# A change to a kernel

A Trainium2 kernel in raw Bass. Each change is traced through the code before it is run; then its result is given, and at the end why.

## The inputs

From the reference program:

~~~python
kernel_name = 'mk_gnn_ffn_d2_gnn_r32_5ab20e'
~~~

The reference program's inputs, by name, type and shape:

~~~text
x: float32 [3125, 256]
src: int32 [50000]
dst: int32 [50000]
edge_attr_5: float32 [50000, 5]
edge_weight: float32 [50000]
node_type_19: int32 [3125]
L0_gnn_eps: float32 [1]
L0_gnn_w1: float32 [256, 256]
L0_gnn_b1: float32 [256]
L0_gnn_w2: float32 [256, 256]
L0_gnn_b2: float32 [256]
L0_ffn_gate_w: float32 [256, 8]
L0_ffn_gate_b: float32 [8]
L0_ffn_w1: float32 [8, 256, 1024]
L0_ffn_b1: float32 [8, 1024]
L0_ffn_w2: float32 [8, 1024, 256]
L0_ffn_b2: float32 [8, 256]
L1_gnn_Wk: float32 [19, 256, 192]
L1_gnn_bk: float32 [19, 192]
L1_gnn_Wq: float32 [19, 256, 192]
L1_gnn_bq: float32 [19, 192]
L1_gnn_Wv: float32 [19, 256, 192]
L1_gnn_bv: float32 [19, 192]
L1_gnn_Wa: float32 [19, 512, 256]
L1_gnn_ba: float32 [19, 256]
L1_gnn_gamma: float32 [19, 256]
L1_gnn_beta: float32 [19, 256]
L1_gnn_w_time: float32 [32]
L1_gnn_b_time: float32 [32]
L1_ffn_W_fx: float32 [256, 512]
L1_ffn_b_fx: float32 [512]
L1_ffn_W_x: float32 [256, 512]
L1_ffn_b_x: float32 [512]
L1_ffn_W_slice: float32 [64, 64]
L1_ffn_b_slice: float32 [64]
L1_ffn_W_q: float32 [64, 64]
L1_ffn_W_k: float32 [64, 64]
L1_ffn_W_v: float32 [64, 64]
L1_ffn_W_out: float32 [512, 256]
L1_ffn_b_out: float32 [256]
L1_ffn_temperature: float32 [1, 8, 1, 1]
~~~

## The kernel

This version passes the check below. Parts that the changes do not touch are left out, as marked.

~~~python
from contextlib import ExitStack
import concourse.bass as bass
from concourse import mybir
ALU = mybir.AluOpType
ACT = mybir.ActivationFunctionType
AX = mybir.AxisListType
F32 = mybir.dt.float32
BF16 = mybir.dt.bfloat16
I32 = mybir.dt.int32
U32 = mybir.dt.uint32
ds = bass.ds
P = 128
# ... lines 13 to 18 left out
NB = 416
U = 4
SL = 4
NG = NB // U
# ... lines 23 to 25 left out
PROJ, TD, H1, DK = 192, 32, 4, 56
KV = 2 * PROJ
ROW = KV + 3 * TD
SROW = D + H1
# ... lines 30 to 36 left out
BIG = 2.0 ** 100
# ... lines 38 to 40 left out
def build(nc, A, out):
    ctx = ExitStack()
    with ctx:
        ctx.enter_context(nc.allow_non_contiguous_dma(reason="small tables of biases and types"))
        sems = {}
        def sem(name):
            if name not in sems:
                sems[name] = ctx.enter_context(nc.semaphore(name))
            return sems[name]
# ... lines 50 to 54 left out
        kv_tab = dram("kv_tab", NT * P, KV)
# ... lines 56 to 61 left out
        typ_kvq = dram("typ_kvq", TT * P, KV + DK)
        typ_y = dram("typ_y", TT * P, D)
        X = sb("X", [P, NT, D])
        XN = sb("XN", [P, NT, D])
        BIGR = sb("BIGR", [P, NT * (SROW + D)])
        ACC = BIGR[:, 0:NT * SROW].rearrange("p (t c) -> p t c", c=SROW)
        AGG = BIGR[:, NT * SROW:].rearrange("p (t c) -> p t c", c=D)
        AR = sb("AR", [P, 15600])
        QS = sb("QS", [P, NT, DK])
        M = sb("M", [P, NT, H1])
        META = [sb("META0", [P, NB, 4]), sb("META1", [P, NB, 4])]
        ident = sb("ident", [P, P])
        identb = sb("identb", [P, P], BF16)
# ... lines 75 to 77 left out
        iotaz = sb("iotaz", [P, P])
        pcol = sb("pcol", [P, 1])
        valid = sb("valid", [P, NT])
        win = [sb("win0", [1, NB], I32), sb("win1", [1, NB], I32)]
        slot_e = [sb("slot_e0", [P, EC], I32), sb("slot_e1", [P, EC], I32)]
# ... lines 83 to 85 left out
        slot_m = sb("slot_m", [P, NT], I32)
        rowof_m = sb("rowof_m", [P, NT], I32)
        gate_p = sb("gate_p", [P, NT])
        slot_t = sb("slot_t", [P, NT], I32)
        rowof_t = sb("rowof_t", [P, NT], I32)
        ttype = sb("ttype", [1, TT], I32)
        def ar(off, *shape, dt=F32):
            n = 1
            for k in shape:
                n *= k
            v = AR[:, off:off + n]
            if dt is not F32:
                v = AR[:, off:off + (n // 2 if dt is BF16 else n)].bitcast(dt)
            if len(shape) == 2:
                v = v.rearrange("p (a b) -> p a b", b=shape[1])
            if len(shape) == 3:
                v = v.rearrange("p (a b c) -> p a b c", b=shape[1], c=shape[2])
            return v
        PS = [ctx.enter_context(nc.psum_tensor(f"ps{k}", [P, 512], F32)) for k in range(8)]
        ids = [ar(0, EC, dt=I32), ar(400, EC, dt=I32)]
# ... lines 106 to 111 left out
        hi_i = ar(15200, EC, dt=I32)
        rk = sb("rk", [P, 5, 32])
        rk_i = sb("rk_i", [P, 32], I32)
        tmpf = BIGR[:, 10400:10816]
        jrow = BIGR[0:1, 12000:12416]
        wt_row = sb("wt_row", [P, 2, TD])
        Z0, Z1 = ar(5200, CC * 3, TD), ar(6160, CC * 3, TD)
        RD = [[ar(7200 + 2560 * s + 1280 * o, CC, REC) for o in range(2)] for s in range(2)]
        scst = [[sb(f"scst{s}{o}", [P, CC], I32) for o in range(2)] for s in range(2)]
# ... lines 121 to 127 left out
        def bc(ap, shape):
            return ap.to_broadcast(shape)
        def ln_vector(ve, tag):
            for t in range(NT):
                ve.bn_stats(bst[:, t % 2, :], X[:, t, :])
# ... lines 133 to 138 left out
            for t in range(NT):
                ve.tensor_scalar(XN[:, t, :], X[:, t, :], mv[:, t, 0:1], rs[:, 3, t:t + 1],
                                 ALU.subtract, ALU.mult).then_inc(sem("xn"), 1)
# ... lines 142 to 156 left out
        def consts_pool(pool):
            pool.memset(ident[:, :], 0.0)
# ... lines 159 to 161 left out
            pool.iota(iotaz[:, :], [[1, P]], base=0, channel_multiplier=0, allow_small_or_imprecise_dtypes=True)
            pool.iota(pcol[:, :], [[0, 1]], base=0, channel_multiplier=1, allow_small_or_imprecise_dtypes=True)
            pool.iota(jrow, [[1, NB]], base=0, channel_multiplier=0, allow_small_or_imprecise_dtypes=True)
            pool.drain()
            pool.affine_select(out=ident[:, :], in_=ident[:, :], compare_op=ALU.not_equal, fill=1.0, base=0,
# ... lines 167 to 170 left out
            pool.tensor_copy(identb[:, :], ident[:, :]).then_inc(sem("consts"), 1)
# ... lines 172 to 174 left out
        def loads_sync(sp):
# ... lines 176 to 178 left out
            sp.dma_start(X[:, 0:24, :], A["x"][0:24 * P, :].rearrange("(t p) d -> p t d", p=P)).then_inc(sem("x_in"), 16)
            sp.dma_start(X[0:TAIL, 24, :], A["x"][24 * P:N, :]).then_inc(sem("x_in"), 16)
            sp.dma_start(attr[0:EP], A["edge_attr_5"].rearrange("(p c) k -> p c k", p=EP)).then_inc(sem("edges_in"), 16)
            sp.dma_start(wgt[0:EP], A["edge_weight"].rearrange("(p c) -> p c", p=EP)).then_inc(sem("edges_in"), 16)
            for k, name in enumerate(("L1_gnn_w_time", "L1_gnn_b_time")):
                sp.dma_start(wt_row[:, k, :], A[name].rearrange("(a n) -> a n", a=1).to_broadcast([P, TD])).then_inc(sem("edges_in"), 16)
            sp.wait_ge(sem("zeros"), 1)
            for tab, rows, cols in ((rec_tab[0], NB * P, REC), (rec_tab[1], NB * P, REC), (moe_in, EX * CAPP, D),
                                    (typ_x, TT * P, D), (typ_agg, TT * P, D)):
                v = zero_view(tab, rows, cols)
                sp.dma_start(v, ZR.unsqueeze(1).to_broadcast([P, v.shape[1], 1024])).then_inc(sem("zeroed"), 16)
# ... lines 190 to 192 left out
        def rank_vector(ve, o):
            ve.tensor_scalar(hi_i[0:EP], ids[o][0:EP], 7, None, ALU.arith_shift_right)
# ... lines 195 to 197 left out
            ve.tensor_scalar(hi_i[0:EP], ids[o][0:EP], 127, None, ALU.bitwise_and)
            ve.tensor_tensor(MASK[0:EP], tmpf[0:EP, 0:EC].unsqueeze(1).to_broadcast([EP, W, EC]),
                             iotaz[0:EP, 0:W].unsqueeze(2).to_broadcast([EP, W, EC]), ALU.is_equal)
            ve.drain()
            ve.tensor_scalar(lo1[o][0:EP], hi_i[0:EP], 1.0, None, ALU.add)
            ve.tensor_reduce(rk[0:EP, 0, 0:W], MASK[0:EP], AX.X, ALU.add).then_inc(sem("tot_e"), 1)
# ... lines 204 to 206 left out
            ve.tensor_scalar(rk_i[:, 0:W], rk_i[:, 0:W], 7, None, ALU.arith_shift_right)
# ... lines 208 to 212 left out
            ve.tensor_tensor(rk[:, 3, 0:W], rk[:, 2, 0:W], rk[:, 1, 0:W], ALU.subtract)
# ... lines 214 to 223 left out
            ve.tensor_reduce(tmpf[0:EP, 0:EC], MASK[0:EP].rearrange("p w j -> p j w"), AX.X, ALU.add)
# ... lines 225 to 227 left out
            for half in range(2):
                js = slice(208 * half, 208 * half + 208)
                ve.drain()
                ve.tensor_tensor(cmp, rk[0:1, 2, 0:W].unsqueeze(1).to_broadcast([1, 208, W]),
                                 jrow[:, js].unsqueeze(2).to_broadcast([1, 208, W]), ALU.is_le)
                ve.drain()
                ve.tensor_reduce(tmpf[0:1, js], cmp, AX.X, ALU.add)
# ... lines 235 to 247 left out
        def embed_vector(ve):
# ... lines 249 to 255 left out
            def body(i, first):
                for s in range(2):
# ... lines 258 to 263 left out
                    ve.tensor_tensor(Z0[0:EP], logt[0:EP, ds(c * 3 * CC, 3 * CC)].unsqueeze(2).to_broadcast([EP, 3 * CC, TD]),
                                     wt_row[0:EP, 0, :].unsqueeze(1).to_broadcast([EP, 3 * CC, TD]), ALU.mult)
                    ve.drain()
                    ve.tensor_tensor(Z0[0:EP], Z0[0:EP], wt_row[0:EP, 1, :].unsqueeze(1).to_broadcast([EP, 3 * CC, TD]), ALU.add)
# ... lines 268 to 270 left out
                    ve.tensor_scalar(Z1[0:EP], Z1[0:EP], MAGIC, -TWO_PI, ALU.subtract, ALU.mult)
# ... lines 272 to 275 left out
                    for o in range(2):
                        r = RD[s][o]
                        ve.tensor_copy(r[0:EP, :, R_META].bitcast(I32), ids[1 - o][0:EP, ds(c * CC, CC)])
# ... lines 279 to 282 left out
        def embed_scalar(act):
            act.wait_ge(sem("edges_in"), 64)
            act.activation(logt[0:EP].rearrange("p (j k) -> p j k", k=3), attr[0:EP, :, 0:3], ACT.Ln, bias=1.0).then_inc(sem("logt"), 1)
            def body(i, first):
                for s in range(2):
                    act.wait_ge(sem("z_ready"), 2 * i + s + 1)
                    z = Z0.rearrange("p (j k) n -> p j k n", k=3)
                    for o, order in enumerate(((1, 0, 2), (2, 0, 1))):
                        for q, k in enumerate(order):
                            ins = act.activation(RD[s][o][0:EP, :, q * TD:(q + 1) * TD], z[0:EP, :, k, :], ACT.Sin)
# ... lines 293 to 323 left out
        def pipe(eng, stages):
            lead = max(ahead for ahead, _ in stages)
            def step(i, s):
                for ahead, f in stages:
                    q = s + ahead
                    f(i + q // SL, q % SL)
            def edge(k):
                for ahead, f in stages:
                    if 0 <= k + ahead < NG:
                        f((k + ahead) // SL, (k + ahead) % SL)
            for k in range(-lead, SL):
                edge(k)
            last = (NG - lead) // SL
            with eng.Fori(1, last) as i:
                for s in range(SL):
                    step(i, s)
            for k in range(last * SL, NG):
                edge(k)
        def later(i, least=1):
            return not (isinstance(i, int) and i < least)
# ... lines 344 to 346 left out
        IST = [sb(f"ist{s}", [P, U], I32) for s in range(SL)]
        def l0_ps(s, u):
            return PS[2 * s + u // 2][:, (u % 2) * D:(u % 2) * D + D]
        def l0_pool(pool):
            pool.wait_ge(sem("meta0"), 64)
            pool.wait_ge(sem("xn_tab"), 16)
            def gather(i, s):
                g = SL * i + s
                if later(i):
                    pool.wait_ge(sem("l0_mm"), g - SL + 1)
                pool.tensor_copy(IST[s][:, :], META[0][:, ds(g * U, U), 0].bitcast(I32)).then_inc(sem("ist"), 1)
# ... lines 358 to 363 left out
            pipe(pool, [(0, gather)])
        def l0_vector(ve):
            ve.wait_ge(sem("meta0"), 64)
            ve.wait_ge(sem("zeroed"), 80)
            ve.memset(BIGR[:, 0:NT * SROW], 0.0)
            ve.drain()
            def weights(i, s):
                g = SL * i + s
                if later(i):
# ... lines 373 to 375 left out
                for u in range(U):
                    ins = ve.tensor_scalar(OW[s][:, u, :], iota1[:, :], MST[s][:, u, 1:2], MST[s][:, u, 2:3],
                                           ALU.is_equal, ALU.mult)
# ... lines 379 to 389 left out
            pipe(ve, [(2, weights), (0, add)])
        def l0_tensor(pe):
            def mm(i, s):
# ... lines 393 to 395 left out
                if later(i):
# ... lines 397 to 400 left out
            pipe(pe, [(0, mm)])
# ... lines 402 to 407 left out
        def mlp_sync(sp):
# ... lines 409 to 414 left out
            sp.dma_start(epsc, A["L0_gnn_eps"].rearrange("(a n) -> a n", a=1).to_broadcast([P, 1])).then_inc(sem("mlp_w"), 16)
        def mlp_vector(ve):
# ... lines 417 to 419 left out
            def body(i, first):
# ... lines 421 to 427 left out
                for s in range(2):
                    t = 2 * i + s
                    ve.wait_ge(sem("mlp_y"), 2 * i + s + 1)
                    x = X[:, ds(t, 1), :].rearrange("p t d -> p (t d)")
# ... lines 432 to 434 left out
        def mlp_tensor(pe):
            pe.wait_ge(sem("mlp_w"), 80)
            def body(i, first):
                for s in range(2):
                    pe.wait_ge(sem("mlp_h"), 2 * i + s + 1)
                    for k in range(2):
                        ins = pe.transpose(PS[s][:, k * P:(k + 1) * P], HS[s][:, k * P:(k + 1) * P], ident[:, :])
# ... lines 442 to 457 left out
        def mlp_scalar(act):
            act.wait_ge(sem("mlp_w"), 80)
            def body(i, first):
                for s in range(2):
                    act.wait_ge(sem("mlp_ht"), 2 * i + s + 1)
                    act.activation(HTS[s].rearrange("p k n -> p (k n)"), PS[s][:, 0:D], ACT.Copy).then_inc(sem("mlp_hts"), 1)
                for s in range(2):
                    act.wait_ge(sem("mlp_z"), 2 * i + s + 1)
                    for f in range(2):
                        act.activation(ZTS[s][:, f, :], PS[2 + s][:, f * P:(f + 1) * P], ACT.Relu,
                                       bias=b1c[:, f:f + 1]).then_inc(sem("mlp_zs"), 1)
            run(act, NH, body)
        def place_tensor(pe, tag, OH, n):
            pe.wait_ge(sem(f"oh_{tag}"), 1)
            pe.matmul(PS[0][:, 0:NT * n], tri[:, :], OH, start=True, stop=True)
            pe.matmul(PS[1][:, 0:NT * n], ones[:, :], OH, start=True, stop=True).then_inc(sem(f"cnt_{tag}"), 1)
        def place_vector(ve, tag, OH, n, TOT, INC, EXC):
# ... lines 475 to 480 left out
            ve.tensor_tensor(EXC, INC, TOT, ALU.subtract)
# ... lines 482 to 505 left out
        def route_tensor(pe):
            pe.wait_ge(sem("gw"), 64)
            pe.transpose(PS[7][:, 0:64], b1raw[0:64, :], ident[0:64, 0:64]).then_inc(sem("b1T"), 1)
            for t in range(NT):
# ... lines 510 to 512 left out
                for k in range(2):
                    ins = pe.transpose(PS[t % 2][:, k * P:(k + 1) * P], XN[:, t, k * P:(k + 1) * P], ident[:, :])
# ... lines 515 to 525 left out
        def route_scalar(act):
            act.wait_ge(sem("b1T"), 1)
            act.activation(b1T, PS[7][:, 0:64], ACT.Copy).then_inc(sem("b1T_sb"), 1)
            for t in range(NT):
# ... lines 530 to 532 left out
                act.activation(XTG[t % 2].rearrange("p k n -> p (k n)"), PS[t % 2][:, 0:D], ACT.Copy).then_inc(sem("xtg"), 1)
            act.wait_ge(sem("gate_sub"), 1)
            act.activation(T8a, T8a, ACT.Exp).then_inc(sem("gate_exp"), 1)
        def route_vector(ve):
            e_row = iotaz[:, 0:EX].unsqueeze(1).to_broadcast([P, NT, EX])
            ve.tensor_scalar(valid[:, 24:25], pcol[:, :], float(TAIL), None, ALU.is_lt)
# ... lines 539 to 543 left out
            ve.tensor_reduce(R26[:, 0, :], LG, AX.X, ALU.max)
            ve.drain()
            ve.tensor_tensor(T8a, LG, R26[:, 0, :].unsqueeze(2).to_broadcast([P, NT, EX]), ALU.subtract).then_inc(sem("gate_sub"), 1)
            ve.tensor_tensor(T8b, LG, R26[:, 0, :].unsqueeze(2).to_broadcast([P, NT, EX]), ALU.is_equal)
# ... lines 548 to 551 left out
            ve.tensor_reduce(R26[:, 1, :], T8b, AX.X, ALU.min)
# ... lines 553 to 555 left out
            ve.tensor_tensor(OHm, e_row, R26[:, 1, :].unsqueeze(2).to_broadcast([P, NT, EX]), ALU.is_equal)
            ve.drain()
            ve.tensor_tensor(OHm, OHm, valid[:, :].unsqueeze(2).to_broadcast([P, NT, EX]), ALU.mult).then_inc(sem("oh_m"), 1)
            ve.wait_ge(sem("gate_exp"), 1)
            ve.tensor_reduce(R26[:, 2, :], T8a, AX.X, ALU.add)
# ... lines 561 to 565 left out
            ve.tensor_reduce(R26[:, 4, :], T8b, AX.X, ALU.add)
# ... lines 567 to 609 left out
        def experts_tensor(pe):
            def body(i, first):
                for s in range(2):
                    e = 2 * i + s
                    pe.wait_ge(sem(f"ex_in{s}"), 48 * (i + 1))
                    for k in range(2):
                        for t in range(4):
                            ins = pe.transpose(PS[k][:, t * P:(t + 1) * P], XE[s][:, t, k * P:(k + 1) * P], ident[:, :])
# ... lines 618 to 636 left out
        def experts_scalar(act):
            act.wait_ge(sem("b1T_sb"), 1)
            def body(i, first):
                for s in range(2):
                    e = 2 * i + s
                    act.activation(b1s[s][:, :], b1T[:, ds(8 * e, 8)], ACT.Copy)
# ... lines 643 to 645 left out
                    act.activation(XET[:, 0, :], PS[0][:, :], ACT.Copy).then_inc(sem("ex_xts"), 1)
                    act.drain()
                    for f in range(8):
# ... lines 649 to 651 left out
                        act.activation(HM[:, f, :], PS[2 + f % 2][:, :], ACT.Relu, bias=b1s[s][:, f:f + 1]).then_inc(sem("ex_hs"), 1)
# ... lines 653 to 668 left out
        OFF = ar(0, NT * D, dt=I32)
# ... lines 670 to 676 left out
        def expert_rows_vector(ve):
# ... lines 678 to 685 left out
            for q, (op, lim) in enumerate(((ALU.is_gt, 3.4028234663852886e38), (ALU.is_lt, -3.4028234663852886e38))):
                ve.tensor_scalar(OFF, y, lim, None, op)
                ve.drain()
                ve.copy_predicated(y, OFF, TENK[:, q:q + 1].to_broadcast([P, NT * D]))
# ... lines 690 to 692 left out
            ve.copy_predicated(y, OFF, valid[:, 25:26].to_broadcast([P, NT * D]))
            ve.drain()
            for t in range(25):
                ins = ve.tensor_tensor(X[:, t, :], X[:, t, :], YG[:, t, :], ALU.add)
            ins.then_inc(sem("x2"), 1)
            ve.drain()
        NTY = ar(6000, NT, dt=I32)
# ... lines 700 to 702 left out
        TBI = ar(8400, T1, dt=I32)
# ... lines 704 to 711 left out
        def types_vector(ve):
            t_row = iotaz[:, 0:T1]
# ... lines 714 to 717 left out
            ve.tensor_tensor(OHt, t_row.unsqueeze(1).to_broadcast([P, NT, T1]), NTF.unsqueeze(2).to_broadcast([P, NT, T1]), ALU.is_equal)
            ve.drain()
            ve.tensor_tensor(OHt, OHt, valid[:, :].unsqueeze(2).to_broadcast([P, NT, T1]), ALU.mult).then_inc(sem("oh_t"), 1)
# ... lines 721 to 723 left out
            ve.tensor_scalar(TBI, TBI, 7, None, ALU.arith_shift_right)
# ... lines 725 to 729 left out
            ve.tensor_tensor(TB[:, 2, :], TB[:, 1, :], TB[:, 0, :], ALU.subtract)
# ... lines 731 to 733 left out
            ve.tensor_tensor(EXCt, EXCt, TB[:, 2, :].unsqueeze(1).to_broadcast([P, NT, T1]), ALU.add)
# ... lines 735 to 737 left out
            ve.tensor_reduce(TR[:, 0, :], EXCt, AX.X, ALU.add)
# ... lines 739 to 742 left out
            ve.tensor_tensor(TCM[0:1], TB[0:1, 1, :].unsqueeze(1).to_broadcast([1, TT, T1]),
                             iotaz[0:1, 0:TT].unsqueeze(2).to_broadcast([1, TT, T1]), ALU.is_le)
            ve.drain()
            ve.tensor_copy(slot_t[:, :], TR[:, 1, :])
            ve.tensor_reduce(TTF[0:1], TCM[0:1], AX.X, ALU.add)
# ... lines 748 to 763 left out
        TROW = [ar(4480 + 440 * s, KV + DK) for s in range(2)]
# ... lines 765 to 782 left out
        def kvq_tensor(pe):
            def body(i, first):
                for s in range(2):
# ... lines 786 to 788 left out
                    for k in range(2):
                        ins = pe.transpose(PS[s][:, k * P:(k + 1) * P], TX[s][:, k * P:(k + 1) * P], ident[:, :])
                    ins.then_inc(sem("kvq_tp"), 1)
                for s in range(2):
# ... lines 793 to 795 left out
                    kv, q = PS[2 + s][:, 0:KV], PS[4 + s]
                    for k in range(2):
                        pe.matmul(kv, TXT[s][:, k, :], TW[s][:, k, 0:KV], start=(k == 0), stop=False)
                    pe.matmul(kv, ones[0:1, :], TBR[s][0:1, 0:KV], start=False, stop=True)
                    for h in range(4):
                        wd = DK if h < 3 else PROJ - 3 * DK
                        c0 = KV + h * DK
                        for k in range(2):
                            pe.matmul(q[:, 0:wd], TXT[s][:, k, :], TW[s][:, k, c0:c0 + wd], start=(h == 0 and k == 0), stop=False,
                                      skip_group_check=True)
                        ins = pe.matmul(q[:, 0:wd], ones[0:1, :], TBR[s][0:1, c0:c0 + wd], start=False, stop=(h == 3),
                                        skip_group_check=True)
                    ins.then_inc(sem("kvq_mm"), 1)
            run(pe, NTY2, body)
        def kvq_scalar(act):
            rows = typ_kvq.rearrange("(b p) d -> b p d", p=P)
            def body(i, first):
                for s in range(2):
# ... lines 814 to 816 left out
                    act.activation(TXT[s].rearrange("p k n -> p (k n)"), PS[s][:, 0:D], ACT.Copy).then_inc(sem("kvq_xt"), 1)
                for s in range(2):
                    it = 2 * i + s
                    act.wait_ge(sem("kvq_mm"), 2 * i + s + 1)
                    if not first:
                        act.wait_ge(sem(f"kvq_out{s}"), 16 * i)
                    act.activation(TROW[s][:, 0:KV], PS[2 + s][:, 0:KV], ACT.Copy).then_inc(sem("kvq_row"), 1)
                    act.activation(TROW[s][:, KV:], PS[4 + s][:, 0:DK], ACT.Copy).then_inc(sem("kvq_row"), 1)
                    act.wait_ge(sem("kvq_row"), 2 * (2 * i + s + 1))
                    act.dma_start(rows[ds(it, 1), :, :].rearrange("b p d -> (b p) d"), TROW[s]).then_inc(sem(f"kvq_out{s}"), 16)
            run(act, NTY2, body)
        KVG = BIGR[:, 0:NT * (KV + DK)].rearrange("p (t d) -> p t d", d=KV + DK)
        def kvq_rows_pool(pool):
            for s in range(2):
                pool.wait_ge(sem(f"kvq_out{s}"), 16 * NTY2)
            for t in range(NT):
                pool.indirect_dma_start(KVG[:, t, :], None, typ_kvq,
                                        bass.IndirectOffsetOnAxis(ap=rowof_t[:, t:t + 1].bitcast(U32), axis=0)
                                        ).then_inc(sem("kvg"), 16)
        def kvq_rows_sync(sp):
            sp.wait_ge(sem("kvg"), 16 * NT)
            kv = kv_tab.rearrange("(t p) d -> p t d", p=P)
            for half in range(2):
                sp.dma_start(kv[:, :, (1 - half) * PROJ:(2 - half) * PROJ], KVG[:, :, half * PROJ:(half + 1) * PROJ]
                             ).then_inc(sem("kv_tab"), 16)
        def kvq_rows_vector(ve):
            ve.wait_ge(sem("kvg"), 16 * NT)
            ve.tensor_copy(QS[:, :, :], KVG[:, :, KV:])
            ve.drain()
# ... lines 846 to 852 stand in the diff
        ATS = [ar(12226 + 16 * s, U * H1) for s in range(2)]
        BM = [ar(12258 + 16 * s, U * H1) for s in range(2)]
        ARG = [ar(12290 + 16 * s, U * H1) for s in range(2)]
        RCP = ar(12322, NT, H1)
        ATT = ar(12428, NB, H1)
        VB = [ar(U * SROW * s, U, SROW) for s in range(SL)]
        def score_sync(sp, o):
            rec = rec_tab[o].rearrange("(b p) c -> p b c", p=P)
            vt = v_tab[o].rearrange("(b p) c -> p b c", p=P)
            if o:
                sp.wait_ge(sem("sum"), NG)
                sp.nop(nofuse=True)
            def load(i, s):
                g = o * NG + SL * i + s
                if later(i):
                    sp.wait_ge(sem("prod"), g - SL + 1)
                    sp.nop(nofuse=True)
                    sp.wait_ge(sem(f"v_out{s}"), 16 * (o * (NG // SL) + i))
                    sp.nop(nofuse=True)
                sp.dma_start(KVR[s][:, :, KV:ROW], rec[:, ds((SL * i + s) * U, U), 0:3 * TD]).then_inc(sem(f"edges{s}"), 16)
            def store(i, s):
                sp.wait_ge(sem(f"rows{s}"), ROWS0 + 64 * (o * (NG // SL) + i + 1))
                sp.nop(nofuse=True)
                sp.dma_start(vt[:, ds((SL * i + s) * U, U), :], KVR[s][:, :, 0:PROJ]).then_inc(sem(f"v_out{s}"), 16)
            pipe(sp, [(0, store), (3, load)])
        ROWS0 = 64 * (NG // SL)
        def score_pool(pool, o):
            pool.wait_ge(sem("kv_tab"), 32)
            if o:
                pool.wait_ge(sem("sum"), NG)
            def gather(i, s):
                g = o * NG + SL * i + s
                if later(i):
                    pool.wait_ge(sem("prod"), g - SL + 1)
                    pool.wait_ge(sem(f"v_out{s}"), 16 * (o * (NG // SL) + i))
                pool.tensor_copy(IST[s][:, :], META[o][:, ds((SL * i + s) * U, U), 0].bitcast(I32)).then_inc(sem("ist"), 1)
                pool.wait_ge(sem("ist"), NG + g + 1)
                pool.nop(nofuse=True)
                for u in range(U):
                    pool.indirect_dma_start(KVR[s][:, u, 0:KV], None, kv_tab,
# ... lines 893 to 908 stand in the diff
            ve.tensor_copy(RCP[:, 0, :], iotaz[:, 0:H1]).then_inc(sem("pass_set"), 1)
            def products(i, s):
                g = o * NG + SL * i + s
                b = (SL * i + s) * U
                ve.wait_ge(sem("q"), g + 1)
                ve.wait_ge(sem(f"rows{s}"), ROWS0 + 64 * (o * (NG // SL) + i + 1))
                ve.wait_ge(sem(f"edges{s}"), 16 * (3 * o * (NG // SL) + i + 1))
                q = PS[2 + s % 2][:, 0:U * 64].rearrange("p (u c) -> p u c", c=64)
                if isinstance(i, int):
                    ve.drain()
                ve.tensor_tensor(PRD.rearrange("p u (h d) -> p u h d", d=DK),
# ... lines 920 to 928 stand in the diff
                ws = loads_of(ve, win[o][0:1, ds(b, U)], W - 1, ET.DVE)
# ... lines 930 to 938 stand in the diff
                    ve.tensor_tensor(m, m, bm[:, u * H1:(u + 1) * H1], ALU.max)
            pipe(ve, [(1, products), (0, maxima)])
            ve.drain()
            ve.tensor_copy(RCP[:, 0, :], iotaz[:, 0:H1]).then_inc(sem("pass_set"), 1)
        def transposes(pe, s):
            for u in range(U):
                ins = pe.transpose(PS[s % 2][:, u * P:(u + 1) * P], OH[s][:, u, :], ident[:, :])
            return ins
# ... lines 947 to 960 stand in the diff
                for u in range(U):
                    q = PS[2 + s % 2][:, u * 64:u * 64 + DK]
                    pe.matmul(q, OT[s % 2][:, u, :], QS[:, ds(ws[u], 1), :].rearrange("p t d -> p (t d)"), start=True, stop=False,
                              skip_group_check=True)
# ... lines 965 to 999 stand in the diff
            sp.wait_ge(sem("prod"), NG * (o + 1))
            sp.nop(nofuse=True)
            rec = rec_tab[o].rearrange("(b p) c -> p b c", p=P)
            vt = v_tab[o].rearrange("(b p) c -> p b c", p=P)
            def load(i, s):
                if later(i):
                    sp.wait_ge(sem("sum"), o * NG + SL * i + s - SL + 1)
                    sp.nop(nofuse=True)
                sp.dma_start(VB[s][:, :, 0:PROJ], vt[:, ds((SL * i + s) * U, U), :]).then_inc(sem(f"edges{s}"), 16)
                sp.dma_start(VB[s][:, :, PROJ:D], rec[:, ds((SL * i + s) * U, U), 0:2 * TD]).then_inc(sem(f"edges{s}"), 16)
            pipe(sp, [(0, load)])
        def sum_vector(ve, o):
            def argument(i, s):
                g = o * NG + SL * i + s
                ve.wait_ge(sem("m"), g + 1)
                if later(i) or s >= 2:
                    ve.wait_ge(sem("exp"), g - 1)
                ve.tensor_tensor(ARG[s % 2], ATT[:, ds((SL * i + s) * U, U), :].rearrange("p u h -> p (u h)"),
                                 PS[2 + s % 2][:, 0:U * H1], ALU.subtract).then_inc(sem("arg"), 1)
            def weigh(i, s):
                ve.wait_ge(sem("exp"), o * NG + SL * i + s + 1)
                for u in range(U):
                    v = VB[s][:, u, 0:H1 * DK].rearrange("p (h d) -> p h d", d=DK)
                    ins = ve.tensor_tensor(v, v, VB[s][:, u, D:SROW].unsqueeze(2).to_broadcast([P, H1, DK]), ALU.mult)
                ins.then_inc(sem("pv"), 1)
            def add(i, s):
                ws = loads_of(ve, win[o][0:1, ds((SL * i + s) * U, U)], W - 1, ET.DVE)
# ... lines 1027 to 1035 stand in the diff
            ve.drain()
            for h in range(H1):
                a = ACC[:, :, h * DK:(h + 1) * DK]
                ve.tensor_tensor(a, a, RCP[:, :, h].unsqueeze(2).to_broadcast([P, NT, DK]), ALU.mult)
            ve.drain()
            if o == 0:
                ve.tensor_copy(AGG, ACC[:, :, 0:D])
            else:
                ve.tensor_tensor(AGG, AGG, ACC[:, :, 0:D], ALU.add).then_inc(sem("agg"), 1)
            ve.drain()
        def sum_tensor(pe, o):
# ... lines 1047 to 1060 stand in the diff
                    ins = pe.matmul(PS[2 + s % 2][:, u * H1:(u + 1) * H1], OT[s % 2][:, u, :],
                                    M[:, ds(ws[u], 1), :].rearrange("p t h -> p (t h)"), start=True, stop=True,
                                    skip_group_check=True)
                ins.then_inc(sem("m"), 1)
# ... lines 1065 to 1087 stand in the diff
                act.wait_ge(sem(f"edges{s}"), 16 * ((3 * o + 1) * (NG // SL) + 2 * (i + 1)))
# ... lines 1089 to 1095 stand in the diff
        AT2 = [ar(4096 + 256 * s, 2, P) for s in range(2)]
        ROWS3 = [ar(4608 + 768 * s, 3 * D) for s in range(2)]
        YT = [ar(6144 + 256 * s, D) for s in range(2)]
        YST = [sb(f"yst{s}", [P, 6]) for s in range(2)]
        YMV = [sb(f"ymv{s}", [P, 2]) for s in range(2)]
        YRS = [sb(f"yrs{s}", [P, 4, 1]) for s in range(2)]
        def agg_pool(pool):
            pool.wait_ge(sem("agg"), 1)
            for t in range(25):
                pool.indirect_dma_start(typ_agg, bass.IndirectOffsetOnAxis(ap=slot_t[:, t:t + 1].bitcast(U32), axis=0),
                                        AGG[:, t, :], None, bounds_check=TT * P - 1, oob_is_err=False
                                        ).then_inc(sem("typ_agg"), 16)
        def proj_sync(sp):
            sp.wait_ge(sem("typ_agg"), 16 * 25)
            wa = A["L1_gnn_Wa"].rearrange("t (k p) n -> p (t k) n", p=P)
            ain = typ_agg.rearrange("(b p) d -> b p d", p=P)
            xin = typ_x.rearrange("(b p) d -> b p d", p=P)
            yout = typ_y.rearrange("(b p) d -> b p d", p=P)
            def body(i, first):
                for s in range(2):
                    it = 2 * i + s
                    ty = loads_of(sp, ttype[0:1, ds(it, 1)], T1 - 1, ET.SP)[0]
                    if not first:
                        sp.wait_ge(sem(f"pj_out{s}"), 16 * i)
                        sp.nop(nofuse=True)
                    sp.dma_start(WA[s], wa[:, ds(ty * 4, 4), :]).then_inc(sem(f"pj_in{s}"), 16)
# ... lines 1122 to 1131 left out
        def proj_tensor(pe):
            def body(i, first):
                for s in range(2):
# ... lines 1135 to 1137 left out
                    for k in range(2):
                        ins = pe.transpose(PS[s][:, k * P:(k + 1) * P], AX2[s][:, 0, k * P:(k + 1) * P], ident[:, :])
# ... lines 1140 to 1149 left out
        def proj_scalar(act):
            def body(i, first):
                for s in range(2):
# ... lines 1153 to 1155 left out
                    act.activation(AT2[s].rearrange("p k n -> p (k n)"), PS[s][:, 0:D], ACT.Copy).then_inc(sem("pj_ts"), 1)
# ... lines 1157 to 1160 left out
        def proj_vector(ve):
            def body(i, first):
# ... lines 1163 to 1178 left out
                for s in range(2):
                    ve.wait_ge(sem("pj_sd"), 2 * i + s + 1)
                    newton(ve, YRS[s], slice(0, 1))
                    ve.tensor_scalar(YT[s], YT[s], YMV[s][:, 0:1], YRS[s][:, 3, :], ALU.subtract, ALU.mult)
# ... lines 1183 to 1197 left out
        def proj_rows_vector(ve):
            ve.wait_ge(sem("y_rows"), 16 * 25)
            for t in range(25):
                ins = ve.tensor_tensor(X[:, t, :], X[:, t, :], YG[:, t, :], ALU.add)
# ... lines 1202 to 1229 left out
        def slice_sync(sp):
# ... lines 1231 to 1245 left out
            ld(TMP[:, 0, :], A["L1_ffn_temperature"].rearrange("a h b c -> (a b c) h").to_broadcast([P, H2]))
        N_SL = 16 * 17
        def slice_prep_vector(ve):
# ... lines 1249 to 1261 left out
            tmp = TMP[:, 1, :].unsqueeze(2).to_broadcast([P, H2, G])
# ... lines 1263 to 1273 left out
        def slice_prep_tensor(pe):
            pe.wait_ge(sem("sl_in"), N_SL)
            pe.wait_ge(sem("bd_zero"), 1)
            for k in range(2):
                for h in range(HP):
                    ins = pe.transpose(PS[k][:, h * P:(h + 1) * P], WX[:, k, h * P:(h + 1) * P], ident[:, :])
# ... lines 1280 to 1284 left out
            for h in range(HP):
                pe.matmul(PS[4][0:1, h * P:(h + 1) * P], BXC[:, h:h + 1], BDS[:, 0, :], start=True, stop=False, skip_group_check=True)
                ins = pe.matmul(PS[4][0:1, h * P:(h + 1) * P], ones[0:1, 0:1], RBS[0:1, :], start=False, stop=True, skip_group_check=True)
            ins.then_inc(sem("wl_ps"), 1)
            pe.wait_ge(sem("wl"), 1)
            for h in range(HP):
                pe.matmul(tok_ps(h), ZC[:, 0:P], ZC[:, 0:2 * (G + 1)], start=True, stop=False, skip_group_check=True)
        def tok_ps(h):
            return PS[6 + h // 2][:, (h % 2) * 256:(h % 2) * 256 + 2 * (G + 1)]
        def slices_tensor(pe):
            for t in range(NT):
# ... lines 1296 to 1299 left out
                for k in range(2):
                    ins = pe.transpose(PS[0][:, k * P:(k + 1) * P], XN[:, t, k * P:(k + 1) * P], ident[:, :])
# ... lines 1302 to 1314 left out
        def slice_tail(pe, t):
# ... lines 1316 to 1320 left out
            for h in range(HP):
                pe.transpose(PS[1][:, h * P:(h + 1) * P], SW[s][:, 2 * h:2 * h + 2, :].rearrange("p h g -> p (h g)"), ident[:, :])
                ins = pe.matmul(tok_ps(h), SW[s][:, 2 * h:2 * h + 2, :].rearrange("p h g -> p (h g)"),
                                FX[s][:, 2 * h:2 * h + 2, :].rearrange("p h g -> p (h g)"), start=False, stop=(t == NT - 1),
                                skip_group_check=True)
            ins.then_inc(sem("sl_mm"), 1)
        def slices_scalar(act):
            for t in range(NT):
# ... lines 1329 to 1332 left out
                act.activation(XT4[s].rearrange("p k n -> p (k n)"), PS[0][:, 0:D], ACT.Copy).then_inc(sem("x4ts"), 1)
# ... lines 1334 to 1336 left out
                act.activation(FX[s][:, :, 0:G], PS[2 + 2 * s][:, :].rearrange("p (h c) -> p h c", c=G), ACT.Copy).then_inc(sem("fxs"), 1)
# ... lines 1338 to 1342 left out
        def slice_turned(act, t):
            act.wait_ge(sem("sl_mm"), t + 1)
            act.activation(SWT[:, t, :, :].rearrange("p h n -> p (h n)"), PS[1][:, :], ACT.Copy).then_inc(sem("sw_t2"), 1)
        def slices_vector(ve):
            for t in range(NT):
# ... lines 1348 to 1352 left out
                ve.tensor_reduce(SM[s][:, 0, :], lg, AX.X, ALU.max)
                ve.drain()
                ve.tensor_tensor(SW[s], lg, SM[s][:, 0, :].unsqueeze(2).to_broadcast([P, H2, G]), ALU.subtract).then_inc(sem("lgs"), 1)
# ... lines 1356 to 1358 left out
                ve.tensor_reduce(SM[s][:, 1, :], SW[s], AX.X, ALU.add)
# ... lines 1360 to 1364 left out
                ve.tensor_tensor(SW[s], SW[s], SM[s][:, 2, :].unsqueeze(2).to_broadcast([P, H2, G]), ALU.mult).then_inc(sem("sw"), 1)
        def tokens_vector(ve):
            ve.wait_ge(sem("sl_mm"), NT)
            for h in range(HP):
# ... lines 1369 to 1389 left out
                ve.tensor_scalar(PP, BDM, BIG, -BIG, ALU.mult, ALU.add)
# ... lines 1391 to 1393 left out
                ve.tensor_reduce(SA[:, 2:3], PP, AX.X, ALU.max)
                ve.drain()
                ve.tensor_scalar(PP, PP, SA[:, 2:3], None, ALU.subtract).then_inc(sem("sc"), 1)
                ve.wait_ge(sem("sc_exp"), h + 1)
                ve.tensor_reduce(SA[:, 3:4], PP, AX.X, ALU.add)
# ... lines 1399 to 1413 left out
        def tokens_tensor(pe):
            pe.wait_ge(sem("sw_t2"), NT)
            for h in range(HP):
                pe.wait_ge(sem("tk"), h + 1)
                pe.transpose(PS[0][:, 0:P], TOK, ident[:, :]).then_inc(sem("tkt_ps"), 1)
# ... lines 1419 to 1425 left out
                pe.transpose(PS[2][:, 0:P], PP, ident[:, :]).then_inc(sem("ppt_ps"), 1)
# ... lines 1427 to 1441 left out
        def final_vector(ve):
            for t in range(25):
                ve.wait_ge(sem("fin_ps"), t + 1)
                ve.tensor_tensor(X[:, t, :], X[:, t, :], PS[4 + t % 4][:, 0:D], ALU.add).then_inc(sem("fin"), 1)
        def final_sync(sp):
            for g in range(4):
                sp.wait_ge(sem("fin"), 6 * g + 6)
                sp.dma_start(out[768 * g:768 * g + 768, :].rearrange("(t p) d -> p t d", p=P), X[:, 6 * g:6 * g + 6, :]
                             ).then_inc(sem("out"), 16)
            sp.wait_ge(sem("fin"), 25)
            sp.dma_start(out[24 * P:N, :], X[0:TAIL, 24, :]).then_inc(sem("out"), 16)
# ... lines 1453 to 1518 left out
        def _(ve):
            ve.memset(ZR, 0.0).then_inc(sem("zeros"), 1)
            ve.memset(X[:, 24:NT, :], 0.0).then_inc(sem("xpad"), 1)
# ... lines 1522 to 1571 left out
~~~

## The check

Each version is built for the chip and then run in the instruction-level simulator with its race detector on. The run must end, and the outputs must be finite and agree with the reference within bounds. A version can fail by a data race, a semaphore race, a deadlock, NaN or inf, wrong values, a read of memory that it has not written, or a refusal by the build. The simulator fills memory that was never written with NaN and refuses most reads of bytes that still belong to an earlier tile. The race detector takes semaphore waits and drains, with what follows from them, as order. Queue order serves between TensorE's matmuls and transposes, except in the row-tile case below; on another engine it does not order a compute instruction's write after an earlier compute instruction's read, whatever the distance. It also counts as data races, when nothing orders them, two engines on one PSUM bank and 32-partition quadrant, reads included; two matmuls from different row tiles of one tiling mode into one bank and quadrant; and two Pool instructions in which different Q7 cores both read or both write the same 16 partitions, the cores being counted from each operand's start partition. A wait on an engine's compute instruction covers its earlier compute instructions. Most reads of SBUF or PSUM bytes last written under another tensor's name are refused, padding included.

## Change 1, to the kernel above

~~~diff
--- before.py
+++ after.py
@@ -846,7 +846,18 @@
         KVR = [ar(U * ROW * s, U, ROW) for s in range(SL)]
         OH = [ar(7680 + 512 * s, U, P) for s in range(SL)]
         OT = [ar(9728 + 512 * s, U, P) for s in range(2)]
-        NEG = [ar(14092 + 256 * s, U, P, dt=BF16) for s in range(SL)]
+        OHB = [ar(7680 + 512 * s, U, P, dt=BF16) for s in range(SL)]
+        SPLIT = [ar(14092 + 24 * s, 3, U * H1, dt=BF16) for s in range(2)]
+        RES = ar(14140, U * H1)
+        SPR = [ar(14160 + 256 * s, H1, P, dt=BF16) for s in range(2)]
+        SEL = ar(14672, U, P, dt=BF16)
+        HEAD = ar(14928, H1)
+        BIGI = ar(14932, P, dt=BF16)
+        NBIG = ar(14996, 4 * P, dt=BF16)
+        ONEB = ar(15252, P, dt=BF16)
+        RIX = ar(15316, 4, dt=I32)
+        RIF = ar(15320, 4)
+        NR = 3 * U * H1
         LO = [ar(10752 + 16 * s, U) for s in range(SL)]
         DIST = ar(10816, U, P)
         PRD = ar(11330, U, H1 * DK)
@@ -893,16 +904,35 @@
                                             bass.IndirectOffsetOnAxis(ap=IST[s][:, u:u + 1].bitcast(U32), axis=0)
                                             ).then_inc(sem(f"rows{s}"), 16)
             pipe(pool, [(0, gather)])
-        def onehots(act, o, i, s, done):
+        def onehots(act, o, i, s, oh, done):
             act.activation(LO[s], META[o][:, ds((SL * i + s) * U, U), 1], ACT.Copy)
             act.drain()
             for u in range(U):
                 act.activation(DIST[:, u, :], iota1[:, :], ACT.Abs, scale=-1.0, bias=LO[s][:, u:u + 1])
             act.drain()
-            act.activation(OH[s].rearrange("p u n -> p (u n)"), DIST.rearrange("p u n -> p (u n)"), ACT.Relu,
+            act.activation(oh[s].rearrange("p u n -> p (u n)"), DIST.rearrange("p u n -> p (u n)"), ACT.Relu,
                            scale=-1.0, bias=1.0).then_inc(sem(done), 1)
+        def spread_consts(ve):
+            ve.tensor_copy(RIX[:, 0:1], pcol[:, :])
+            ve.memset(NBIG, -BIG)
+            ve.memset(ONEB, 1.0)
+            ve.tensor_scalar(BIGI, ident[:, :], BIG, None, ALU.mult)
+            ve.drain()
+            ve.tensor_scalar(RIX[:, 1:2], RIX[:, 0:1], 3, None, ALU.bitwise_and)
+            ve.tensor_scalar(RIX[:, 2:3], RIX[:, 0:1], 15, None, ALU.bitwise_and)
+            ve.drain()
+            ve.tensor_scalar(RIX[:, 3:4], RIX[:, 2:3], 2, None, ALU.arith_shift_right)
+            ve.drain()
+            ve.tensor_copy(RIF, RIX)
+            ve.drain()
+            ve.tensor_scalar(HEAD, iotaz[:, 0:H1], RIF[:, 1:2], None, ALU.is_equal)
+            ve.tensor_scalar(RCP[:, 1, :], iotaz[:, 0:U], RIF[:, 3:4], None, ALU.is_equal)
+            ve.drain()
+            ve.tensor_copy(SEL, RCP[:, 1, :].unsqueeze(2).to_broadcast([P, U, P]))
         def score_vector(ve, o):
             ve.wait_ge(sem("kv_tab"), 32)
+            if o == 0:
+                spread_consts(ve)
             ve.memset(BIGR[:, 0:NT * SROW], 0.0)
             ve.memset(M[:, :, :], -1.0e30)
             ve.drain()
@@ -920,9 +950,18 @@
                                  KVR[s][:, :, PROJ:KV + TD].rearrange("p u (h d) -> p u h d", d=DK),
                                  q[:, :, 0:DK].unsqueeze(2).to_broadcast([P, U, H1, DK]), ALU.mult).then_inc(sem("prod"), 1)
                 ve.drain()
+                ats, part = ATS[s % 2], SPLIT[s % 2]
+                ve.tensor_reduce(ats, PRD.rearrange("p u (h d) -> p (u h) d", d=DK), AX.X, ALU.add)
+                ve.drain()
                 if later(i) or s >= 2:
-                    ve.wait_ge(sem("bm"), U * (g - 1))
-                ve.tensor_reduce(ATS[s % 2], PRD.rearrange("p u (h d) -> p (u h) d", d=DK), AX.X, ALU.add).then_inc(sem("att"), 1)
+                    ve.wait_ge(sem("flip"), g - 1)
+                ve.tensor_copy(part[:, 0, :], ats)
+                ve.drain()
+                ve.tensor_tensor(RES, ats, part[:, 0, :], ALU.subtract)
+                ve.drain()
+                ve.tensor_copy(part[:, 1, :], RES)
+                ve.drain()
+                ve.tensor_tensor(part[:, 2, :], RES, part[:, 1, :], ALU.subtract).then_inc(sem("att"), 1)
             def maxima(i, s):
                 g = o * NG + SL * i + s
                 b = (SL * i + s) * U
@@ -930,9 +969,12 @@
                 ve.tensor_copy(ATT[:, ds(b, U), :].rearrange("p u h -> p (u h)"), ATS[s % 2])
                 bm = BM[s % 2]
                 for u in range(U):
-                    ve.wait_ge(sem("bm"), U * g + u + 1)
-                    ve.tensor_reduce(bm[:, u * H1:(u + 1) * H1], PS[4 + u][:, :].rearrange("p (h e) -> p h e", e=P),
-                                     AX.X, ALU.max).then_inc(sem("bmr"), 1)
+                    if u % 2 == 0:
+                        ve.wait_ge(sem("bm"), 2 * g + u // 2 + 1)
+                    ins = ve.tensor_reduce(bm[:, u * H1:(u + 1) * H1], PS[4 + u][:, :].rearrange("p (h e) -> p h e", e=P),
+                                           AX.X, ALU.max)
+                    if u % 2:
+                        ins.then_inc(sem("bmr"), 1)
                 for u in range(U):
                     ve.drain()
                     m = M[:, ds(ws[u], 1), :].rearrange("p t h -> p (t h)")
@@ -947,14 +989,16 @@
         def score_tensor(pe, o):
             def turn(i, s):
                 g = o * NG + SL * i + s
-                pe.wait_ge(sem("oh"), g + 1)
+                pe.wait_ge(sem("oh"), o * NG + g + 1)
                 if later(i) or s >= 2:
-                    pe.wait_ge(sem("ot"), 2 * (g - 1))
-                transposes(pe, s).then_inc(sem("ohT"), 1)
+                    pe.wait_ge(sem("ot"), o * NG + g - 1)
+                for u in range(U):
+                    ins = pe.matmul(PS[s % 2][:, u * P:(u + 1) * P], OHB[s][:, u, :], identb[:, :], start=True, stop=True)
+                ins.then_inc(sem("ohT"), 1)
             def queries(i, s):
                 g = o * NG + SL * i + s
                 ws = loads_of(pe, win[o][0:1, ds((SL * i + s) * U, U)], W - 1, ET.PE)
-                pe.wait_ge(sem("ot"), 2 * (g + 1))
+                pe.wait_ge(sem("ot"), o * NG + g + 1)
                 pe.wait_ge(sem(f"edges{s}"), 16 * (3 * o * (NG // SL) + i + 1))
                 if later(i) or s >= 2:
                     pe.wait_ge(sem("prod"), g - 1)
@@ -965,35 +1009,48 @@
                     ins = pe.matmul(PS[2 + s % 2][:, u * 64 + DK - TD:u * 64 + DK], ident[:, :], KVR[s][:, u, KV + 2 * TD:ROW],
                                     start=False, stop=True, skip_group_check=True)
                 ins.then_inc(sem("q"), 1)
+            def flip(i, s):
+                g = o * NG + SL * i + s
+                pe.wait_ge(sem("att"), g + 1)
+                if later(i) or s >= 2:
+                    pe.wait_ge(sem("spr"), g - 1)
+                pe.matmul(PS[2 + s % 2][0:NR, 2 * P:3 * P], SPLIT[s % 2].rearrange("p a c -> p (a c)"), identb[:, :],
+                          start=True, stop=True, skip_group_check=True).then_inc(sem("flip"), 1)
             def spread(i, s):
                 g = o * NG + SL * i + s
-                pe.wait_ge(sem("att"), g + 1)
+                pe.wait_ge(sem("spr"), g + 1)
                 for u in range(U):
-                    if later(i) or s:
-                        pe.wait_ge(sem("bmr"), U * g + u - U + 1)
-                    pe.matmul(PS[4 + u][:, :], identb[:, :], NEG[s][:, u, :].unsqueeze(1).to_broadcast([P, H1, P]),
-                              start=True, stop=False, skip_group_check=True)
-                    for h in range(H1):
-                        ins = pe.matmul(PS[4 + u][:, h * P:(h + 1) * P], ATS[s % 2][:, u * H1 + h:u * H1 + h + 1].to_broadcast([P, P]),
-                                        ident[:, :], start=False, stop=(h == 3), skip_group_check=True)
-                    ins.then_inc(sem("bm"), 1)
-            pipe(pe, [(2, queries), (3, turn), (0, spread)])
+                    if u % 2 == 0 and (later(i) or s):
+                        pe.wait_ge(sem("bmr"), 2 * g + u // 2 - 1)
+                    pe.matmul(PS[4 + u][:, :], ONEB[0:1, :], NBIG[0:1, :], start=True, stop=False, skip_group_check=True)
+                    pe.matmul(PS[4 + u][:, :], OHB[s][:, u, :], BIGI.unsqueeze(1).to_broadcast([P, H1, P]),
+                              start=False, stop=False, skip_group_check=True)
+                    ins = pe.matmul(PS[4 + u][:, :], SEL[0:NR, u, :], SPR[s % 2][0:NR].rearrange("p h e -> p (h e)"),
+                                    start=False, stop=True, skip_group_check=True)
+                    if u % 2:
+                        ins.then_inc(sem("bm"), 1)
+            pipe(pe, [(2, queries), (3, turn), (0, spread), (1, flip)])
         def score_scalar(act, o):
             def onehot(i, s):
                 if later(i):
-                    act.wait_ge(sem("ohT"), o * NG + SL * i + s - SL + 1)
-                onehots(act, o, i, s, "oh")
+                    act.wait_ge(sem("bm"), 2 * (o * NG + SL * i + s - SL + 1))
+                onehots(act, o, i, s, OHB, "oh")
             def copies(i, s):
                 g = o * NG + SL * i + s
-                act.wait_ge(sem("ohT"), g + 1)
+                act.wait_ge(sem("ohT"), o * NG + g + 1)
                 if later(i) or s >= 2:
                     act.wait_ge(sem("q"), g - 1)
                 act.activation(OT[s % 2].rearrange("p u n -> p (u n)"), PS[s % 2][:, :], ACT.Copy).then_inc(sem("ot"), 1)
-                if later(i):
-                    act.wait_ge(sem("bm"), U * (g - SL + 1))
-                act.activation(NEG[s].rearrange("p u n -> p (u n)"), PS[s % 2][:, :], ACT.Copy, scale=BIG, bias=-BIG).then_inc(sem("ot"), 1)
+            def heads(i, s):
+                g = o * NG + SL * i + s
+                act.wait_ge(sem("flip"), g + 1)
+                if later(i) or s >= 2:
+                    act.wait_ge(sem("bm"), 2 * (g - 1))
+                for h in range(H1):
+                    ins = act.activation(SPR[s % 2][0:NR, h, :], PS[2 + s % 2][0:NR, 2 * P:3 * P], ACT.Copy, scale=HEAD[0:NR, h:h + 1])
+                ins.then_inc(sem("spr"), 1)
             act.wait_ge(sem("pass_set"), 2 * o + 1)
-            pipe(act, [(0, copies), (1, onehot)])
+            pipe(act, [(2, copies), (0, heads), (3, onehot)])
         def sum_sync(sp, o):
             for s in range(SL):
                 sp.wait_ge(sem(f"v_out{s}"), 16 * (NG // SL) * (o + 1))
@@ -1027,9 +1084,11 @@
                 ve.wait_ge(sem("sum"), o * NG + SL * i + s + 1)
                 for u in range(U):
                     a = ACC[:, ds(ws[u], 1), :].rearrange("p t d -> p (t d)")
-                    ve.tensor_tensor(a, a, PS[4 + u][:, 0:SROW], ALU.add).then_inc(sem("add"), 1)
+                    ins = ve.tensor_tensor(a, a, PS[4 + u][:, 0:SROW], ALU.add)
+                    if u == U - 1:
+                        ins.then_inc(sem("add"), 1)
                     ve.drain()
-            pipe(ve, [(1, weigh), (2, argument), (0, add)])
+            pipe(ve, [(1, weigh), (0, add), (2, argument)])
             ve.tensor_scalar(RCP, ACC[:, :, D:SROW], 1.0e-16, None, ALU.add)
             ve.drain()
             ve.reciprocal(RCP, RCP)
@@ -1047,14 +1106,14 @@
             pe.wait_ge(sem("pass_set"), 2 * o + 2)
             def turn(i, s):
                 g = o * NG + SL * i + s
-                pe.wait_ge(sem("oh2"), g + 1)
+                pe.wait_ge(sem("oh"), (o + 1) * NG + g + 1)
                 if later(i) or s >= 2:
-                    pe.wait_ge(sem("ot2"), g - 1)
-                transposes(pe, s).then_inc(sem("oh2T"), 1)
+                    pe.wait_ge(sem("ot"), (o + 1) * NG + g - 1)
+                transposes(pe, s).then_inc(sem("ohT"), 1)
             def lookup(i, s):
                 g = o * NG + SL * i + s
                 ws = loads_of(pe, win[o][0:1, ds((SL * i + s) * U, U)], W - 1, ET.PE)
-                pe.wait_ge(sem("ot2"), g + 1)
+                pe.wait_ge(sem("ot"), (o + 1) * NG + g + 1)
                 if later(i) or s >= 2:
                     pe.wait_ge(sem("arg"), g - 1)
                 for u in range(U):
@@ -1065,23 +1124,23 @@
             def sums(i, s):
                 g = o * NG + SL * i + s
                 pe.wait_ge(sem("pv"), g + 1)
+                if later(i) or s:
+                    pe.wait_ge(sem("add"), g)
                 for u in range(U):
-                    if later(i) or s:
-                        pe.wait_ge(sem("add"), U * g + u - U + 1)
                     ins = pe.matmul(PS[4 + u][:, 0:SROW], OH[s][:, u, :], VB[s][:, u, :], start=True, stop=True)
                 ins.then_inc(sem("sum"), 1)
-            pipe(pe, [(3, turn), (0, sums), (3, lookup)])
+            pipe(pe, [(0, sums), (2, lookup), (3, turn)])
         def sum_scalar(act, o):
             def onehot(i, s):
                 if later(i):
                     act.wait_ge(sem("sum"), o * NG + SL * i + s - SL + 1)
-                onehots(act, o, i, s, "oh2")
+                onehots(act, o, i, s, OH, "oh")
             def copies(i, s):
                 g = o * NG + SL * i + s
-                act.wait_ge(sem("oh2T"), g + 1)
+                act.wait_ge(sem("ohT"), (o + 1) * NG + g + 1)
                 if later(i) or s >= 2:
                     act.wait_ge(sem("m"), g - 1)
-                act.activation(OT[s % 2].rearrange("p u n -> p (u n)"), PS[s % 2][:, :], ACT.Copy).then_inc(sem("ot2"), 1)
+                act.activation(OT[s % 2].rearrange("p u n -> p (u n)"), PS[s % 2][:, :], ACT.Copy).then_inc(sem("ot"), 1)
             def exponentials(i, s):
                 g = o * NG + SL * i + s
                 act.wait_ge(sem("arg"), g + 1)
@@ -1089,7 +1148,7 @@
                 act.activation(VB[s][:, :, D:SROW], ARG[s % 2].rearrange("p (u h) -> p u h", h=H1), ACT.Exp,
                                scale=float(DK) ** -0.5).then_inc(sem("exp"), 1)
             act.wait_ge(sem("pass_set"), 2 * o + 2)
-            pipe(act, [(1, copies), (0, exponentials), (2, onehot)])
+            pipe(act, [(0, exponentials), (2, onehot), (1, copies)])
         WA = [ar(1024 * s, 4, D) for s in range(2)]
         WS = [ar(2048 + 512 * s, 2, D) for s in range(2)]
         AX2 = [ar(3072 + 512 * s, 2, D) for s in range(2)]
~~~

### Trace

1. The diff, hunk by hunk.
 - Layout: NEG goes. OHB (bf16, 7680+512s), SPLIT, RES, SPR, SEL, HEAD, BIGI, NBIG, ONEB, RIX and RIF enter AR from 14092 up, and NR = 48.
 - `onehots` takes a target buffer, `spread_consts` is added on Vector, and `score_vector` calls it for o == 0.
 - `products`: the reduce into ATS is followed by a three-way bf16 split, the wait is now on `flip`, and `att` moves to the last part.
 - `maxima`: `bm` and `bmr` count two per group.
 - `score_tensor`: `turn` uses matmuls from OHB, `flip` is new and writes `PS[2 + s % 2][0:NR, 256:384]`, `spread` uses ONEB/NBIG, OHB/BIGI and SEL/SPR, and the pipe order changes.
 - `score_scalar`: the NEG copy goes, `heads` reads PS[2 + s % 2] and writes SPR, and the pipe becomes (2, copies), (0, heads), (3, onehot).
 - Sum pass: `add` counts one per group, `oh2`/`ot2`/`oh2T` merge into `oh`/`ot`/`ohT`, and the stage orders change.

2. Space in AR. SPLIT takes 24 words each, 14092 to 14140. RES ends at 14156. SPR takes 256 words each, 14160 to 14672. SEL ends at 14928, HEAD at 14932, BIGI at 14996, NBIG at 15252, ONEB at 15316, RIX at 15320 and RIF at 15324. The arena has 15600. ATT is 12428 + 416*4 = 14092, so it touches SPLIT without overlap. Does OHB[s] run into OHB[s+1]? It holds 256 words in a stride of 512, so no.

3. Constants. Partition p = 16a + 4u + h. RIX column 1 is p & 3 = h, and column 3 is (p & 15) >> 2 = u. HEAD is the mask on h and SEL the mask on u, with drains between dependent steps. All four RIX columns are written before `tensor_copy(RIF, RIX)`. `RCP[:, 1, :]` has H1 = 4 columns and `iotaz[:, 0:U]` has 4. Scalar reads HEAD after `pass_set`, whose increment is on a Vector instruction after these writes, so it covers them. TensorE reads OHB, NBIG, BIGI and SEL after waits on `oh` or `spr`, which follow `pass_set`. Closed.

4. Values. The out of `flip` is the 48 x 128 transpose of the three parts. `heads` scales it by the head mask, and SEL sums the three parts of (u, h) onto every output row. The first matmul puts -2^100 everywhere, and the second adds 2^100 exactly where the edge row and column share a node, giving exact 0 there. Three bf16 parts then restore the fp32 score. Elsewhere the result is about -1.27e30, below the M seed of -1e30. Correct.

5. Operands. Both matmul inputs are bf16 in each new matmul, outputs are fp32 of at most 512 columns, and all contractions start at partition 0, so no second row tile arises. `flip` has start=True on bank 2 or 3, quadrants 0 and 1, and clears bits there. Does it cut an open query group? `queries` ends with stop=True before `flip` is issued, and TensorE matmuls complete in order. Closed.

6. Counts of merged semaphores. In score pass o, `oh` starts at 2*o*NG, and `o*NG + g + 1` with g = o*NG + local gives 2*o*NG + local + 1. In the sum pass, `(o+1)*NG + g + 1` gives (2o+1)*NG + local + 1. Each of `oh`, `ot` and `ohT` has a single incrementing engine. `bm` is 2 per group: for u = 0 `maxima` waits 2g+1, for u = 2 it waits 2g+2. `spread` waits `bmr` 2g-1 and then 2g, exactly the pairs of group g-1. `add` >= g covers group g-1. Closed.

7. Startup, for a deadlock. TensorE: k=-3 turn(0); k=-2 queries(0), turn(1); k=-1 queries(1), turn(2), flip(0); k=0 queries(2), turn(3), spread(0), flip(1). Scalar: k=-3 onehot(0); k=-2 copies(0), onehot(1); k=-1 copies(1), onehot(2); k=0 copies(2), heads(0), onehot(3). Vector: k=-1 products(0); k=0 products(1), maxima(0). flip(0) needs `att` 1 from products(0), which needs queries(0). heads(0) needs flip(0), turn(3) needs onehot(3) after heads(0), and spread(0) needs `spr` 1. No cycle. In a middle trip, onehot(k+3) needs `bm` 2k, which spread(k-1) gives. Also closed.

8. SBUF reuse. SPLIT[s % 2] is rewritten after `flip` >= g-1, which covers flip(g-2). SPR[s % 2] is rewritten after `bm` >= 2(g-1), which covers spread(g-2). OHB[s] is rewritten after `bm` 2(g-3), which covers spread(g-4). ATS[s % 2] is read by maxima(g-2) before products(g) on Vector, with drains between.

9. Banks 2 and 3. Three engines now use them: TensorE in `queries` and `flip`, Vector in `products`, and Scalar in `heads`. Question: is queries(g+2), same bank as group g, ordered after heads(g)? `queries` waits on `ot` at `o * NG + g + 1`, on `edges`, and on `prod` at `g - 1`. Take queries(2), first pass: `ot` >= 3, which is copies(2); `edges2` >= 16, a DMA; `prod` >= 1, which is products(0). heads(0) is behind copies(2) on Scalar, so `ot` = 3 says nothing of it. products(0) comes before flip(0), which heads(0) waits for. The first TensorE wait on `spr` is in spread(0), issued after queries(2) and turn(3).

10. Could another path order them? flip(0) is issued just before queries(2), and heads(0) needs only `flip` >= 1. So after copies(2), Scalar runs heads(0), reading `PS[2][0:48, 256:384]`, while TensorE writes `PS[2][:, 0:64*4]` for group 2. In the reverse direction, heads(0) does not wait for `q` = 3: copies(2) waited only for `q` >= 1. The columns are disjoint, but partitions 0-47 of one bank are shared. The Trainium skill's PSUM page states that two engines on one bank and 32-partition quadrant collide even at disjoint columns. The same holds at k = 50: queries(52) needs `prod` 51 and copies(52), and heads(50) follows copies(52).

11. Other pairs on these banks. products(g+2) against heads(g): maxima(g) precedes it on Vector and waits for `bm` of spread(g), which waits for `spr`. Ordered. flip(g+2) against heads(g): spread(g) precedes it on TensorE. Ordered. flip(g) against products(g): the `att` wait covers it. Only `queries` against `heads` is open.

12. Weighing. Layout, values, counts and startup hold. The unordered pair in steps 9 and 10 is present at the very first groups and at every trip, and no printed wait separates it. The expected first failure is a PSUM bank conflict between TensorE and Scalar on bank 2, reported as a data race.

Verdict before the run: it fails with a data race (chance of passing: 4 in 100).

### Result

The version failed with a data race.

~~~text
PsumBankConflict: PSUM bank conflict (core 0): PE WRITE(ps2) and the earlier Activation READ(ps2) both use PSUM bank 2, partitions 0-31, and nothing orders them: the earlier instruction is Activation instruction #631 and engine PE is only synchronized with Activation instructions through #627.
Prior Instruction I-2770 : ACT Activation out=[dt.bfloat16@AR_set+28704:[[31200, 48], [1, 128]]] in=[dt.float32@ps2_set+256:[[512, 48], [1, 128]], 0, dt.float32@AR_set+14931:[[15600, 48], [1, 1]], 0] func=ActivationFunctionType.Copy  update:S[spr]++1
Current Instruction I-5123 :  PE Matmult out=[dt.float32@ps2_set:[[512, 128], [1, 56]]] in=[dt.float32@QS_set:R[PE_tmp_5121][[1456, 128], [1, 56]], dt.float32@AR_set+9728:[[15600, 128], [1, 128]]] start_tensor_calc=True stop_tensor_calc=False tile_size=(128, 128) tile_position=(0, 0) 
~~~

## Trying a fix

Steps 9 and 10 found this: I-2770 is the `heads` copy for h = 3 (14931 = `HEAD` + 3), and I-5123 is the `queries` matmul for u = 0. PE's coverage stops at #627, before #631. `queries` must also await `spr` of group g-2.

~~~diff
--- before.py
+++ after.py
@@ -1003,4 +1003,5 @@
                 if later(i) or s >= 2:
                     pe.wait_ge(sem("prod"), g - 1)
+                    pe.wait_ge(sem("spr"), g - 1)
                 for u in range(U):
                     q = PS[2 + s % 2][:, u * 64:u * 64 + DK]
~~~

`spr` rises once per group on the last head copy, so g - 1 covers heads(g-2), the previous Scalar reader of the bank. heads(k) needs flip(k) and spread(k-2), both issued before queries(k+2), and copies(k+2) needs turn(k+2), also earlier, so no cycle appears. The second pass keeps the count, since g includes `o * NG`. The remaining risk is a fault hidden until now, for instance in the arena above 14092 or the reordered sum pass. Chance of passing: 87 in 100.

The patched version passed the check.

The run confirms that the missing order was `queries` after `heads` two groups earlier; the patched version was not run on a chip. The patch cures the fault and keeps all of the change. It gives up any overlap of queries(g) with heads(g-2). The kept `prod` wait is now implied, since `spr` follows `flip`, `att` and `prod`. A `q` wait in `heads`, for `g + 3`, would order the pair the other way, but in the last two groups of a pass that count is never reached within the pass, so it would need a lower limit there; this was not run.

## Why change 1 failed

The deciding rule is that only one engine at a time may access a given PSUM bank and 32-partition quadrant, whatever the columns. It comes from the check and from the Trainium skill's PSUM page.

Before the change, only TensorE in `queries` and Vector in `products` used banks 2 and 3 in the score pass, and the waits on `q` and `prod` ordered them both ways.

That page measured TensorE write against ScalarE read raising `PSUM_COLLISION` with wrong read data, disjoint columns included. On a chip the read could return wrong data whenever the two overlap in time; this was not run there.

The trace in hindsight. The forecast before the first run was right. Step 9 decided it, by asking whether queries(g+2) follows heads(g), and step 10 added that disjoint columns of one bank do not help. Recounted for the late group of step 10: the spread(49) issued before queries(52) has waited only for `spr` 50, which is heads(49), so heads(50) stays open.

One phrase of step 4 is false. With `OHB[s][:, u, :]` as the stationary operand and `BIGI` as the moving one, the output rows are nodes and the columns are edges, so 2^100 is added where the column's edge has the row's node, not where two edges share one. The verdict does not rest on it.

The first result confirms the pair on bank 2. It does not test the values of step 4 or the later counts. The pass of the patched version supports those in the simulator, since it keeps that arithmetic, the merged semaphores and the pipe orders.

To carry over. When a change gives another engine a read in spare columns of a double-buffered PSUM bank, check that every access of another engine to the same bank and 32-partition quadrant is ordered before or after that read. For the next writer, a wait on the reader, or on a later compute instruction of the reader's engine, serves. A wait on an instruction that the reader's engine issued before the read does not cover it.
